# A change to a kernel

A Trainium2 kernel in raw Bass for eight cores. Each change is traced through the code before it is run; then its result is given, and at the end why.

## The inputs

From the reference program:

~~~python
kernel_name = 'mk_conv_preact_d1_conv_nchw64_92bac9'
_drawn_inputs = setup_inputs
def setup_inputs(seed: int = 0):
    np.random.seed(seed)
    _w = jnp.asarray
    def _rec_inputs():
        import jax
        import jax.numpy as jnp
        _gk = jax.random.key(seed)
        x = -0.000125 + 0.9999 * jax.random.normal(jax.random.fold_in(_gk, 1), (8, 64, 256, 256), jnp.float32)
        return x
    x = _rec_inputs()
    def _L0_conv_setup():
        import jax, jax.numpy as jnp
        import numpy as np
        P = 4
        key = jax.random.key(seed)
        k = jax.random.split(key, 6)
        B, C, H, W, HID = (8, 64, 256, 256, 256)
        return {'x': jax.random.normal(k[0], (B, C, H, W), dtype=jnp.float32), 'w1': jax.random.normal(k[1], (HID, C), dtype=jnp.float32) * 0.05, 'b1': jax.random.normal(k[2], (HID,), dtype=jnp.float32) * 0.05, 'w2': jax.random.normal(k[3], (C, HID), dtype=jnp.float32) * 0.05, 'b2': jax.random.normal(k[4], (C,), dtype=jnp.float32) * 0.05, 'cweight': jax.random.normal(k[5], (P, P // 2 + 1, C, 2), dtype=jnp.float32)}
    _L0_conv_all = _L0_conv_setup()
    _L0_conv_in = {k: v for k, v in _L0_conv_all.items() if k in ('w1', 'b1', 'w2', 'b2', 'cweight', )}
    del _L0_conv_all
    return {
        "x": x,
        "L0_conv_w1": _L0_conv_in["w1"],
        "L0_conv_b1": _L0_conv_in["b1"],
        "L0_conv_w2": _L0_conv_in["w2"],
        "L0_conv_b2": _L0_conv_in["b2"],
        "L0_conv_cweight": _L0_conv_in["cweight"],
    }
def setup_inputs(seed=0):
    import zlib
    import numpy as np
    out = dict(_drawn_inputs(seed))
    spreads = {}
    factors = {}
    for name, (base, spread) in spreads.items():
        noise = np.random.default_rng([zlib.crc32(name.encode()), seed]).standard_normal(out[name].shape)
        drawn = base * np.exp(spread * noise) if base else spread * noise
        out[name] = jnp.asarray(drawn.astype(out[name].dtype))
    for name, factor in factors.items():
        out[name] = (out[name] * factor).astype(out[name].dtype)
    return out
~~~

## The kernel

This version passes the check below.

~~~python
from contextlib import ExitStack
import numpy as np
import concourse.bass as bass
from concourse import mybir
F32 = mybir.dt.float32
F32R = mybir.dt.float32r
ALU = mybir.AluOpType
ACT = mybir.ActivationFunctionType
B, C, H, W, HID = 8, 64, 256, 256, 256
CORES = B
PATCH = 4
POS = PATCH * PATCH
EPS = 1e-5
P = 128
SETS = HID // C
NI = 2
CW = 512
CHUNKS = H // PATCH
SQ = 32
BLK = CW // SQ
CH, CL = C // SQ, SQ
QUARTERS = P // SQ
BATCHES = (32, 16)
BURSTS = [(sum(BATCHES[:b]), chunks, cl, CW // (chunks * BLK)) for b, chunks in enumerate(BATCHES)
          for cl in range(0, CL, QUARTERS * CW // (chunks * BLK))]
IN_BURSTS = len(BURSTS) * NI
SMALL = 8
N = SMALL * BLK
HALVES = 2
PART = 2 * CW // N
SMALLS = [(first, cl) for first in range(sum(BATCHES), CHUNKS, SMALL) for cl in range(0, CL, PART)]
GROUPS = IN_BURSTS + len(SMALLS)
LAST = GROUPS - 1
FIRST_LAST = LAST + 1 - CL // PART
EVERY = CHUNKS // GROUPS
RING = 4
SUMS = 8
BURST_PAIRS = range(16, 28)
STAT = 6
FREQS = PATCH * (PATCH // 2 + 1) * 2 * 2
SEL = CH * 2
PARTS = (HID, SETS * C, SETS, 1, SEL, CL, P, POS)
TRIPLE = 3
HALF_CHUNK = STAT // TRIPLE
MARKS = (32, 48, 56)
PIECES = [4] * 15 + [2, 1, 1]
LOADS = [(sum(PIECES[:n]), chunks) for n, chunks in enumerate(PIECES)]
PACED = 24
IDLE = 2
IDLE_MEAN = 3
IDLE_CENTRED = 1
STEPS = 2
TWO = 2
COUPLES = CHUNKS // TWO
AHEAD = 2
LAG = 2
Y_IN_Z = range(1, 16, 2)
KEPT = 6
IN_FLIGHT = 4
def filter_tables():
    alpha = np.zeros((CH, FREQS, NI, CH, POS, 2))
    beta = np.zeros((CH, FREQS, POS))
    r, s = np.divmod(np.arange(POS), PATCH)
    f = 0
    for u in range(PATCH):
        for v in range(PATCH // 2 + 1):
            angle = 2 * np.pi * (u * r + v * s) / PATCH
            k = (2 if v == 1 else 1) / POS
            cos, sin = np.round(np.cos(angle)), np.round(np.sin(angle))
            for one, two in ((cos, cos), (sin, sin), (-cos, sin), (sin, cos)):
                for ch in range(CH):
                    alpha[ch, f, :, ch] = k * one[None, :, None]
                    beta[ch, f] = two
                f += 1
    return alpha.reshape(CH * FREQS, P), beta.reshape(CH * FREQS, POS)
def selections():
    _, ch, _, p = np.indices((NI, CH, POS, 2)).reshape(4, P)
    return np.stack([(ch == a) & (p == b) for a in range(CH) for b in range(2)], axis=1)
def program(nc, x, xo, smalls, out):
    ctx = ExitStack()
    with ctx:
        def sb(name, shape, dt=F32):
            return ctx.enter_context(nc.sbuf_tensor(name, shape, dt))
        def ps(name, shape):
            return ctx.enter_context(nc.psum_tensor(name, shape, F32))
        def sem(name):
            return ctx.enter_context(nc.semaphore(name))
        image = sb("image", [P, CHUNKS, CW])
        hid = sb("hid", [P, KEPT, NI, CW])
        ysb = sb("ysb", [P, 2, TWO, CW])
        sums = sb("sums", [P, RING, CH, CW])
        wconv = sb("wconv", [P, CL, C])
        small = sb("small", [P, sum(PARTS)])
        w1scaled = sb("w1scaled", [P, HID])
        scaled = sb("scaled", [CH * FREQS, CL, POS])
        stats = sb("stats", [P, CHUNKS * HALF_CHUNK, TRIPLE])
        members = sb("members", [P, NI * 2, TRIPLE])
        group = sb("group", [P, 2])
        early = sb("early", [P, 2])
        nmean = sb("nmean", [P, 1])
        var = sb("var", [P, 1])
        rstd = sb("rstd", [P, 1])
        nhalf = sb("nhalf", [P, 1])
        spare = sb("spare", [P, 1])
        ends = [sum(PARTS[:n + 1]) for n in range(len(PARTS))]
        w1, w2, b1, b2, sel, cw, alpha, beta = (small[:, e - n:e] for e, n in zip(ends, PARTS))
        w2 = w2.rearrange("p (s c) -> p s c", s=SETS)
        cw, alpha, beta = (t[0:CH * FREQS] for t in (cw, alpha, beta))
        hps = ps("hps", [P, 2, NI, CW])
        yps = ps("yps", [P, TWO, CW])
        zps = ps("zps", [P, NI, CW])
        small_in = sem("small_in")
        x_in = [sem(f"x_in{n}") for n in range(IN_FLIGHT)]
        xo_in = [sem(f"xo_in{n}") for n in range(SUMS)]
        x_out = [sem(f"x_out{n}") for n in range(SUMS)]
        scaled_ready = sem("scaled_ready")
        taps_ready = sem("taps_ready")
        wconv_ready = sem("wconv_ready")
        counted = sem("counted")
        nmean_ready = sem("nmean_ready")
        var_ready = sem("var_ready")
        rstd_ready = sem("rstd_ready")
        nhalf_ready = sem("nhalf_ready")
        centred = sem("centred")
        w1_scaled = sem("w1_scaled")
        mm1_done = sem("mm1_done")
        gelu_done = sem("gelu_done")
        mm2_done = sem("mm2_done")
        ycopied = sem("ycopied")
        transposed = sem("transposed")
        z_ready = sem("z_ready")
        z_added = sem("z_added")
        def turned(c):
            return image[:, c].rearrange("p (l b) -> p b l", b=BLK)
        def channel(first, chunks, l, rows):
            return image[rows, first:first + chunks, l * BLK:(l + 1) * BLK]
        def h_of(u):
            return zps[:] if u == LAG else hps[:, (u if u < LAG else u - 1) % 2]
        def y_of(j):
            return zps[:] if j in Y_IN_Z else yps[:]
        def z_of(n):
            if n < IN_BURSTS:
                return (yps, zps)[n % NI][:]
            return (hps[:, 0], hps[:, 1], yps[:], zps[:])[n - FIRST_LAST] if n >= FIRST_LAST else zps[:]
        def sum_of(n):
            first = (n - IN_BURSTS) * EVERY
            return sums[:, n % RING] if n < IN_BURSTS else image[:, first:first + EVERY]
        block = ctx.enter_context(nc.Block())
        @block.sync
        def _(sp):
            def load(piece):
                first, chunks = LOADS[piece]
                of = slice(first, first + chunks)
                sp.dma_start(image[:, of], x[:, of]).then_inc(x_in[piece % IN_FLIGHT], 16)
            def load_sums(n):
                sp.dma_start(sum_of(n), xo[:, n]).then_inc(xo_in[n % SUMS], 16)
            for piece in range(IN_FLIGHT):
                load(piece)
            for piece in range(IN_FLIGHT, len(LOADS)):
                sp.wait_ge(x_in[piece % IN_FLIGHT], 16 * (piece // IN_FLIGHT))
                load(piece)
            for n in range(RING):
                load_sums(n)
            for n in range(LAST):
                sp.wait_ge(z_added, n + 1)
                sp.dma_start(out[:, n], sum_of(n)).then_inc(x_out[n % SUMS], 16)
                if 1 <= n <= IN_BURSTS - RING:
                    sp.wait_ge(x_out[(n - 1) % SUMS], 16 * ((n - 1) // SUMS + 1))
                    load_sums(n - 1 + RING)
                if IN_BURSTS - SUMS <= n < GROUPS - SUMS:
                    load_sums(n + SUMS)
            for ch in range(CH):
                sp.wait_ge(z_added, LAST + 1 + ch)
                sp.dma_start(out[:, LAST, ch], sum_of(LAST)[:, ch]).then_inc(x_out[LAST % SUMS], 16)
            for k in range(SUMS):
                sp.wait_ge(x_out[k], 16 * ((LAST + 1) // SUMS + (CH - 1 if k == LAST % SUMS else 0)))
        @block.gpsimd
        def _(pool):
            pool.wait_ge(small_in, 16)
            nc.gpsimd.tensor_tensor(scaled[:], cw.unsqueeze(2).broadcast_to([CH * FREQS, CL, POS]),
                                    beta.unsqueeze(1).broadcast_to([CH * FREQS, CL, POS]),
                                    ALU.mult).then_inc(scaled_ready, 1)
            pool.wait_ge(nhalf_ready, 1)
            pool.wait_ge(var_ready, 1)
            nc.gpsimd.tensor_tensor(rstd[:], var[:], nhalf[:], ALU.pow).then_inc(rstd_ready, 1)
        @block.scalar
        def _(act):
            def gelu(u):
                act.wait_ge(mm1_done, u + 1)
                nc.scalar.activation(hid[:, u % KEPT], h_of(u), ACT.Gelu,
                                     bias=b1[:, u % SETS:u % SETS + 1]).then_inc(gelu_done, 1)
            def copy_y(j):
                act.wait_ge(mm2_done, j + 1)
                if j >= 2:
                    act.wait_ge(transposed, TWO * (j - 1))
                if j < COUPLES - 1:
                    nc.scalar.activation(ysb[:, j % 2], y_of(j), ACT.Identity,
                                         bias=b2[:, 0:1]).then_inc(ycopied, TWO)
                else:
                    for a in range(TWO):
                        nc.scalar.activation(ysb[:, j % 2, a], yps[:, a], ACT.Identity,
                                             bias=b2[:, 0:1]).then_inc(ycopied, 1)
            act.dma_start(small[:], smalls).then_inc(small_in, 16)
            act.wait_ge(nhalf_ready, 1)
            nc.scalar.activation(spare[:], nhalf[:], ACT.Gelu)
            act.wait_ge(small_in, 16)
            act.wait_ge(taps_ready, 1)
            taps = zps[:, 0].rearrange("p (l o) -> p l o", o=POS)
            places = wconv[:].rearrange("p l (a o q) -> p a q l o", a=CH, o=POS)
            for n in range(SEL):
                last = nc.scalar.activation(places[:, n // 2, n % 2], taps, ACT.Copy, scale=sel[:, n:n + 1])
            last.then_inc(wconv_ready, 1)
            for u in range(LAG):
                gelu(u)
            for u in range(LAG, SETS * (BURST_PAIRS[0] + 1) + LAG):
                gelu(u)
                j, s = divmod(u - LAG, SETS)
                if s == SETS - 1:
                    copy_y(j)
            for j in BURST_PAIRS:
                for u in range(SETS * j + 6, SETS * j + 10):
                    gelu(u)
                copy_y(j + 1)
            for u in range(SETS * BURST_PAIRS[-1] + 10, COUPLES * SETS + LAG):
                if u < COUPLES * SETS:
                    gelu(u)
                j, s = divmod(u - LAG, SETS)
                if s == SETS - 1:
                    copy_y(j)
        @block.vector
        def _(dve):
            V = nc.vector
            def gather(out, first, chunks):
                behind = HALF_CHUNK * (first + chunks)
                from_ = HALF_CHUNK * first - (1 if first else 0)
                dve.drain()
                done = V.bn_aggr(out, stats[:, from_:behind].rearrange("p u s -> p (u s)"))
                if first + chunks == CHUNKS:
                    done.then_inc(counted, 1)
                dve.drain()
            def condense(first, mark):
                gather(early[:], first, mark - first)
                triple = stats[:, HALF_CHUNK * mark - 1]
                V.memset(triple[:, 0:1], mark * CW)
                V.tensor_copy(triple[:, 1:2], early[:, 0:1])
                V.tensor_scalar(triple[:, 2:3], early[:, 1:2], mark * CW, None, ALU.mult)
            def moments():
                gather(members[:, 0, 1:], MARKS[-1], CHUNKS - MARKS[-1])
                V.tensor_copy(members[0:C, 1], members[C:P, 0])
                V.tensor_copy(members[C:P, 1], members[0:C, 0])
                dve.drain()
                V.stream_shuffle(members[:, NI:], members[:, 0:NI],
                                 [m ^ 1 for m in range(32)]).then_inc(counted, 1)
                dve.drain()
                V.bn_aggr(group[:], members[:].rearrange("p u s -> p (u s)"))
                dve.drain()
                V.tensor_scalar(var[:], group[:, 1:2], EPS, None, ALU.add).then_inc(var_ready, 1)
                V.tensor_scalar(nmean[:], group[:, 0:1], -1.0, None, ALU.mult).then_inc(nmean_ready, 1)
            def centre(j):
                for c in range(TWO * j, TWO * j + TWO):
                    V.tensor_scalar(image[:, c], image[:, c], nmean[:], None, ALU.add).then_inc(centred, 1)
            def transpose(j, a):
                dve.wait_ge(ycopied, TWO * j + a + 1)
                V.transpose(turned(TWO * j + a), ysb[:, j % 2, a]).then_inc(transposed, 1)
            def add_x(n):
                dve.wait_ge(z_ready, n // NI + 1 if n < IN_BURSTS else n + 1 - IN_BURSTS // NI)
                dve.wait_ge(xo_in[n % SUMS], 16 * (n // SUMS + 1))
                part = sum_of(n)
                if n < LAST:
                    V.tensor_tensor(part, z_of(n), part, ALU.add).then_inc(z_added, 1)
                else:
                    for i in range(NI):
                        V.tensor_tensor(part[:, i], z_of(n)[:, i], part[:, i], ALU.add).then_inc(z_added, 1)
            V.memset(nhalf[:], -0.5).then_inc(nhalf_ready, 1)
            V.memset(members[:, :, 0:1], 1.0)
            for piece, (first, chunks) in enumerate(LOADS):
                if first in MARKS:
                    condense(max((0, *(m for m in MARKS if m < first))), first)
                dve.wait_ge(x_in[piece % IN_FLIGHT], 16 * (piece // IN_FLIGHT + 1))
                for c in range(first, first + chunks):
                    done = V.bn_stats(stats[:, HALF_CHUNK * c:HALF_CHUNK * (c + 1)], image[:, c])
                    if c >= CHUNKS - PACED:
                        done.then_inc(counted, 1)
            moments()
            dve.wait_ge(nmean_ready, 1)
            centre(0)
            dve.wait_ge(rstd_ready, 1)
            V.tensor_scalar(w1scaled[:, 0:C], w1[:, 0:C], rstd[:], None, ALU.mult).then_inc(w1_scaled, 1)
            V.tensor_scalar(w1scaled[:, C:], w1[:, C:], rstd[:], None, ALU.mult).then_inc(w1_scaled, 1)
            for j in range(1, AHEAD):
                centre(j)
            for j in range(COUPLES):
                n = IN_BURSTS + j - BURST_PAIRS[-1] - 2
                if IN_BURSTS <= n:
                    add_x(n)
                if j + AHEAD < COUPLES:
                    centre(j + AHEAD)
                transpose(j, 0)
                if j in BURST_PAIRS:
                    k = BURST_PAIRS.index(j)
                    add_x(NI * k)
                    add_x(NI * k + 1)
                transpose(j, 1)
            for n in range(FIRST_LAST - 1, GROUPS):
                add_x(n)
        @block.tensor
        def _(pe):
            T = nc.tensor
            def tiles():
                for i in range(NI):
                    for a in range(TWO):
                        h = i if a == 0 else 1 - i
                        yield a, i, h, slice(i * C, (i + 1) * C), slice(h * C, (h + 1) * C)
            def mm1(u):
                j, s = divmod(u, SETS)
                if s == 0:
                    pe.wait_ge(centred, TWO * (j + 1))
                if u < 2:
                    pe.wait_ge(w1_scaled, u + 1)
                if u > LAG:
                    pe.wait_ge(gelu_done, u - (2 if u <= 2 * LAG else 1))
                h = h_of(u)
                for a, i, _, own, there in tiles():
                    last = T.matmul(h[there, i], w1scaled[own, s * C:(s + 1) * C], image[own, TWO * j + a],
                                    start=True, stop=True)
                last.then_inc(mm1_done, 1)
            def mm2(u):
                j, s = divmod(u, SETS)
                pe.wait_ge(gelu_done, u + 1)
                if j > 1 and s == 0:
                    pe.wait_ge(ycopied, TWO * (j if j > Y_IN_Z[-1] + 1 else j - 1))
                if j - 1 in BURST_PAIRS and s == 0:
                    pe.wait_ge(z_added, NI * BURST_PAIRS.index(j - 1) + 1)
                y = y_of(j)
                for a, i, h, own, there in tiles():
                    last = T.matmul(y[own, h], w2[there, s], hid[there, u % KEPT, i],
                                    start=s == 0, stop=s == SETS - 1)
                if s == SETS - 1:
                    last.then_inc(mm2_done, 1)
            def convolve_burst(k, j):
                first, chunks, cl, fours = BURSTS[k]
                n = chunks * BLK
                pe.wait_ge(transposed, first + chunks)
                pe.wait_ge(ycopied, TWO * (j + 1))
                if k:
                    pe.wait_ge(z_added, NI * k)
                for m in range(fours):
                    for q in range(QUARTERS):
                        l = cl + m * QUARTERS + q
                        for row in range(QUARTERS):
                            i, ch = divmod(row, CH)
                            rows = slice(row * SQ, (row + 1) * SQ)
                            last = T.matmul(z_of(NI * k + i)[q * SQ:(q + 1) * SQ, ch, m * n:(m + 1) * n],
                                            wconv[rows, l, ch * SQ:(ch + 1) * SQ],
                                            channel(first, chunks, l, rows), start=True, stop=True)
                last.then_inc(z_ready, 1)
            def convolve(n):
                first, cl = SMALLS[n - IN_BURSTS]
                pe.wait_ge(transposed, first + SMALL)
                if n < FIRST_LAST:
                    pe.wait_ge(z_added, n)
                if n == LAST:
                    pe.wait_ge(z_added, FIRST_LAST)
                for j in range(PART):
                    m, h = divmod(j, HALVES)
                    for i in range(NI):
                        rows = slice(i * C, (i + 1) * C)
                        last = T.matmul(z_of(n)[h * C:(h + 1) * C, i, m * N:(m + 1) * N], wconv[rows, cl + j],
                                        channel(first, SMALL, cl + j, rows), start=True, stop=True)
                last.then_inc(z_ready, 1)
            pe.wait_ge(small_in, 16)
            pe.wait_ge(scaled_ready, 1)
            T.matmul(zps[:, 0], alpha, scaled[:].rearrange("p l o -> p (l o)"),
                     start=True, stop=True).then_inc(taps_ready, 1)
            def idle(products):
                for _ in range(products):
                    T.matmul(hps[:, 0, 0, 0:P], wconv[:, 0:2].rearrange("p l c -> p (l c)"),
                             wconv[:, 2:4].rearrange("p l c -> p (l c)"), start=True, stop=True)
            pe.wait_ge(wconv_ready, 1)
            for c in range(PACED):
                pe.wait_ge(counted, c + 1)
                idle(IDLE)
            for step in range(STEPS):
                pe.wait_ge(counted, PACED + step + 1)
                idle(IDLE)
            pe.wait_ge(nmean_ready, 1)
            idle(IDLE_MEAN)
            for c in range(TWO):
                pe.wait_ge(centred, c + 1)
                idle(IDLE_CENTRED)
            for u in range(LAG):
                mm1(u)
            for u in range(LAG, SETS * (BURST_PAIRS[0] + 1) + LAG):
                mm1(u)
                mm2(u - LAG)
            for j in BURST_PAIRS:
                first = SETS * j + 6
                mm1(first)
                mm1(first + 1)
                convolve_burst(BURST_PAIRS.index(j), j)
                mm1(first + 2)
                mm1(first + 3)
                for v in range(SETS * (j + 1), SETS * (j + 2)):
                    mm2(v)
            n = IN_BURSTS
            convolve(n)
            for u in range(SETS * BURST_PAIRS[-1] + 10, COUPLES * SETS + LAG):
                if u < COUPLES * SETS:
                    mm1(u)
                mm2(u - LAG)
                if (u - LAG) % SETS == SETS - 1:
                    n += 1
                    convolve(n)
            pe.wait_ge(ycopied, CHUNKS)
            for n in range(FIRST_LAST, GROUPS):
                convolve(n)
def kernel(x, L0_conv_w1, L0_conv_b1, L0_conv_w2, L0_conv_b2, L0_conv_cweight):
    import concourse.bacc as bacc
    from concourse.bass_utils import run_bass_kernel_spmd
    w1t = np.asarray(L0_conv_w1).T
    alphas, betas = filter_tables()
    by_freq = np.asarray(L0_conv_cweight).reshape(PATCH, PATCH // 2 + 1, CH, CL, 2).transpose(2, 0, 1, 4, 3)
    small = [
        np.concatenate([w1t] * NI),
        np.concatenate([np.asarray(L0_conv_w2).T.reshape(SETS, C, C).transpose(1, 0, 2).reshape(C, SETS * C)] * NI),
        np.concatenate([np.asarray(L0_conv_b1).reshape(SETS, C).T] * NI),
        np.concatenate([np.asarray(L0_conv_b2)] * NI)[:, None],
        selections(),
        np.repeat(by_freq.reshape(CH * FREQS // 2, CL), 2, axis=0),
        alphas,
        betas,
    ]
    smalls = np.zeros((P, sum(PARTS)), np.float32)
    for n, a in enumerate(small):
        smalls[:len(a), sum(PARTS[:n]):sum(PARTS[:n + 1])] = a
    tiled = np.asarray(x).reshape(B, CH, CL, CHUNKS, PATCH, NI, BLK, 2, PATCH)
    placed = tiled.transpose(0, 5, 1, 2, 3, 6, 4, 8, 7).reshape(B, P, CHUNKS, CW)
    crossed = tiled.copy()
    crossed[:, :, :, :, :, 1] = tiled[:, :, :, np.arange(CHUNKS) ^ 1][:, :, :, :, :, 1]
    onto = np.empty((B, P, GROUPS, CH, CW), np.float32)
    for k, (first, chunks, cl, fours) in enumerate(BURSTS):
        part = crossed[:, :, cl:cl + QUARTERS * fours, first:first + chunks]
        part = part.reshape(B, CH, fours, QUARTERS, chunks, PATCH, NI, BLK, 2, PATCH)
        onto[:, :, NI * k:NI * (k + 1)] = part.transpose(0, 3, 5, 9, 8, 6, 1, 2, 4, 7).reshape(B, P, NI, CH, CW)
    for n, (first, cl) in enumerate(SMALLS, IN_BURSTS):
        part = crossed[:, :, cl:cl + PART, first:first + SMALL]
        part = part.reshape(B, CH, PART // HALVES, HALVES, SMALL, PATCH, NI, BLK, 2, PATCH)
        onto[:, :, n] = part.transpose(0, 3, 1, 5, 9, 8, 6, 2, 4, 7).reshape(B, P, NI, CW)
    maps = [{"x": np.ascontiguousarray(placed[b]), "xo": np.ascontiguousarray(onto[b]), "smalls": smalls} for b in range(B)]
    nc = bacc.Bacc("TRN2", target_bir_lowering=False, num_devices=CORES)
    args = [nc.dram_tensor(name, a.shape, mybir.dt.from_np(a.dtype), kind="ExternalInput").ap()
            for name, a in maps[0].items()]
    out = nc.dram_tensor("out", (P, GROUPS, CH, CW), F32, kind="ExternalOutput").ap()
    program(nc, *args, out)
    result = run_bass_kernel_spmd(nc, maps, core_ids=list(range(CORES)))
    sums = np.stack([core["out"] for core in result.results])
    crossed = np.empty_like(tiled)
    for k, (first, chunks, cl, fours) in enumerate(BURSTS):
        part = sums[:, :, NI * k:NI * (k + 1)].reshape(B, QUARTERS, PATCH, PATCH, 2, NI, CH, fours, chunks, BLK)
        crossed[:, :, cl:cl + QUARTERS * fours, first:first + chunks] = part.transpose(
            0, 6, 7, 1, 8, 2, 5, 9, 4, 3).reshape(B, CH, QUARTERS * fours, chunks, PATCH, NI, BLK, 2, PATCH)
    for n, (first, cl) in enumerate(SMALLS, IN_BURSTS):
        part = sums[:, :, n].reshape(B, HALVES, CH, PATCH, PATCH, 2, NI, PART // HALVES, SMALL, BLK)
        crossed[:, :, cl:cl + PART, first:first + SMALL] = part.transpose(
            0, 2, 7, 1, 8, 3, 6, 9, 5, 4).reshape(B, CH, PART, SMALL, PATCH, NI, BLK, 2, PATCH)
    result = crossed.copy()
    result[:, :, :, :, :, 1] = crossed[:, :, :, np.arange(CHUNKS) ^ 1][:, :, :, :, :, 1]
    return result.reshape(B, C, H, W)
~~~

## The check

Each version is built for the chip and then run in the instruction-level simulator with its race detector on. The run must end, and the outputs must be finite and agree with the reference within bounds. A version can fail by a data race, a semaphore race, a deadlock, NaN or inf, wrong values, a read of memory that it has not written, or a refusal by the build. The simulator fills memory that was never written with NaN and refuses most reads of bytes that still belong to an earlier tile.

## Change 1, to the kernel above

~~~diff
--- before.py
+++ after.py
@@ -161,19 +161,11 @@
                 load(piece)
             for n in range(RING):
                 load_sums(n)
-            for n in range(LAST):
-                sp.wait_ge(z_added, n + 1)
-                sp.dma_start(out[:, n], sum_of(n)).then_inc(x_out[n % SUMS], 16)
-                if 1 <= n <= IN_BURSTS - RING:
-                    sp.wait_ge(x_out[(n - 1) % SUMS], 16 * ((n - 1) // SUMS + 1))
-                    load_sums(n - 1 + RING)
-                if IN_BURSTS - SUMS <= n < GROUPS - SUMS:
-                    load_sums(n + SUMS)
-            for ch in range(CH):
-                sp.wait_ge(z_added, LAST + 1 + ch)
-                sp.dma_start(out[:, LAST, ch], sum_of(LAST)[:, ch]).then_inc(x_out[LAST % SUMS], 16)
-            for k in range(SUMS):
-                sp.wait_ge(x_out[k], 16 * ((LAST + 1) // SUMS + (CH - 1 if k == LAST % SUMS else 0)))
+            for n in range(IN_BURSTS - RING):
+                sp.wait_ge(x_out[n % SUMS], 16 * (n // SUMS + 1))
+                load_sums(n + RING)
+                if n + RING >= IN_BURSTS - SUMS:
+                    load_sums(n + RING + SUMS)
         @block.gpsimd
         def _(pool):
             pool.wait_ge(small_in, 16)
@@ -183,6 +175,14 @@
             pool.wait_ge(nhalf_ready, 1)
             pool.wait_ge(var_ready, 1)
             nc.gpsimd.tensor_tensor(rstd[:], var[:], nhalf[:], ALU.pow).then_inc(rstd_ready, 1)
+            for n in range(LAST):
+                pool.wait_ge(z_added, n + 1)
+                pool.dma_start(out[:, n], sum_of(n)).then_inc(x_out[n % SUMS], 16)
+            for ch in range(CH):
+                pool.wait_ge(z_added, LAST + 1 + ch)
+                pool.dma_start(out[:, LAST, ch], sum_of(LAST)[:, ch]).then_inc(x_out[LAST % SUMS], 16)
+            for k in range(SUMS):
+                pool.wait_ge(x_out[k], 16 * ((LAST + 1) // SUMS + (CH - 1 if k == LAST % SUMS else 0)))
         @block.scalar
         def _(act):
             def gelu(u):
~~~

### Trace

1. The hunks in order.
- Hunk 1 (`block.sync`): removes the stores of `out`, the `z_added` waits and the final `x_out` waits. It leaves a loop over `IN_BURSTS - RING` trips that waits on `x_out`, loads `n + RING` and sometimes also loads `n + RING + SUMS`. It touches `sums`, `image`, `xo_in` and `x_out`.
- Hunk 2 (`block.gpsimd`): adds the removed stores and waits after the `pow`. It touches `z_added`, `x_out`, `sums`, `image` and `out`.

2. Constants. `BLK` = 16. A burst over 32 chunks covers 4 values of `cl`, giving 8 bursts. A burst over 16 chunks covers 8 values, giving 4 bursts. So there are 12 bursts and `IN_BURSTS` = 24. `SMALLS` has 2 × 4 = 8 entries, so `GROUPS` = 32, `LAST` = 31, `FIRST_LAST` = 28 and `EVERY` = 2. `sum_of(24)` is `image[:, 0:2]`, `sum_of(25)` is `image[:, 2:4]`, and `sum_of(31)` is `image[:, 14:16]`.

3. Are all groups still loaded, once each? The prologue loads 0 to 3. The new loop has n = 0..19 and `load_sums(n + RING)` gives 4..23. `n + RING >= IN_BURSTS - SUMS` means n >= 12, and `load_sums(n + RING + SUMS)` then gives 24..31. The set is complete; the question is when each load is issued.

4. Ring reuse in `sums`. Trip n = 0 waits `x_out[0] >= 16` and loads 4 into slot 0, which store 0 has read. Trip n = 7 waits `x_out[7] >= 16` and loads 11 into slot 3, read by store 7. Trip n = 19 waits `x_out[3] >= 48` and loads 23 into slot 3. The slot is the one group n held each time, and the awaited count includes store n. Reuse of the ring is ordered, provided the `x_out` counts are unambiguous.

5. Can `x_out[n % SUMS]` be filled by store n + 8 before the sync wait for store n? Store n + 8 needs `z_added >= n + 9`, hence `add_x(n + 8)`. For n + 8 <= 23 that add waits for load n + 8, issued in trip n + 4, after the wait of trip n. For store 24 and later, the Vector queue runs `add_x(23)` first, and load 23 leaves only in trip 19, after the last sync wait. No ambiguity there. The closing waits on gpsimd ask for 64 on seven semaphores and 16 × (4 + 1) = 80 on `x_out[7]`, which equals everything posted.

6. Gpsimd itself. `rstd` is issued before any store, so `rstd_ready` does not wait on the stores. Each store waits `z_added >= n + 1`, and the last group waits 32 and 33, matching the two increments of the `else` branch in `add_x`. Source and destination are SBUF and DRAM with the same dtype, legal for a software-generated DMA. Nothing forms a cycle: loads follow stores, stores follow adds, and adds need only loads up to their own index.

7. Now the moved loads into `image`. Formerly `load_sums(n + SUMS)` followed `sp.wait_ge(z_added, n + 1)` with n from 16, so load 24 was issued after `z_added >= 17`. Group 16 belongs to burst 8, and bursts 0..7, the ones that read chunks 0..31, had then finished. Now load 24 is issued in trip 12, after `x_out[4] >= 32`. That proves store 12 complete, hence `z_added >= 13`. Group 12 belongs to burst 12 // 2 = 6.

8. Does anything still read chunks 0 and 1 after burst 6? `BURSTS[7]` is first = 0, chunks = 32, cl = 28, fours = 1. It reads `channel(first, chunks, l, rows)`, that is `image[rows, 0:32, l * 16:(l + 1) * 16]` for l = 28..31, so columns 448..511 of chunks 0..31. Load 24 writes all 512 columns of chunks 0 and 1 on all partitions. The bytes overlap.

9. Is burst 7 ordered before load 24 by another path? Burst 7 waits `transposed >= 32`, `ycopied`, and `pe.wait_ge(z_added, NI * k)` = 14. It is issued in the pair j = 23, after `add_x(13)`, whereas load 24 needs only store 12. Its completion raises `z_ready` to 8, which leads to `add_x(14)` and `z_added` 15; trip 12 does not wait on that. In the other direction, burst 7 waits on no `xo_in`. So the DMA write and the TensorE reads are unordered both ways.

10. Trip 13 repeats it: `x_out[5] >= 32` proves store 13, again burst 6, and load 25 writes chunks 2 and 3, also read by burst 7. Trip 14 waits for store 14, which follows burst 7's `z_ready`, so loads 26 and later are safe against the bursts of the first batch. Chunks 0..15 are outside the second batch (32..47) and the smalls (48..63).

11. The semaphores of these loads. In trip 12, load 16 and load 24 are issued back to back, and both add 16 to `xo_in[0]`, since 16 % 8 = 24 % 8 = 0. `add_x(16)` waits `xo_in[0] >= 48`, from a base of 32 after loads 0 and 8. The Trainium skill's DMA page states that two DMAs in flight sharing one semaphore let such a count be filled partly by the later one's early engine completions, and that DMAs from one queue do not complete in order. So 48 can be reached with load 16 incomplete. The same holds for pairs 17/25 up to 23/31. This is a true semaphore race.

12. Which is met first? Burst 7 runs in pair j = 23. The Vector engine reaches the `xo_in[0] >= 48` wait in `add_x(16)` in pair j = 24, and only after `z_ready >= 9`, from burst 8, which follows burst 7 on the TensorE queue. By then the conflict over chunks 0 and 1 can already have been met. Load 24 might land later than that wait, but even then its write would be unordered with burst 7's reads.

13. Weighing. The stores on gpsimd, the ring reuse and the `x_out` counts close. Two faults remain, both from loading 24..31 four groups earlier. The unordered overwrite of `image[:, 0:4]` against burst 7's reads exists on every schedule and involves the earlier instruction; the shared `xo_in` count comes second. Wrong values could follow from either, but the race detector is expected to stop the run first. The forecast is a data race on `image`, with the semaphore race as the nearest alternative.

Verdict before the run: it fails with a data race (chance of passing: 3 in 100).

### Result

The version failed with a data race.

~~~text
RaceCondition: Single-core race (core 0)
READ(image) without proper synchronization with prior op WRITE(image) that updates xo_in0 to 64, but this READ only waited on xo_in0 >= 32. The prior op is SDMA packets on HWDGE queue of SP (qSPDynamicHW) engines 0,1,2,3,4,5,6,7,8,9,10,11,12,13,14,15 (#35 on engine 0).
Prior Instruction I-114 :  SP DMACopy out=[dt.float32@image_set:[[32768, 128], [1, 1024]]] in=[dt.float32@xo_set+24576:[[32768, 128], [1, 1024]]] queue=qSPDynamicHW mode=Copy oob_is_err=True cce_op=AluOpType.bypass single_packet=False ant_dge_precooked=True  update:S[xo_in0]+=16
Current Instruction I-2248 :  PE Matmult wait:S[z_added]>=14 out=[dt.float32@yps_set:[[1024, 32], [1, 512]]] in=[dt.float32@image_set+448:[[32768, 32], [512, 32], [1, 16]], dt.float32@wconv_set+1792:[[2048, 32], [1, 32]]] start_tensor_calc=True stop_tensor_calc=True tile_size=(32, 32) tile_position=(0, 0) 
~~~

## Trying a fix

Steps 7 to 9 found this: I-114 is load 24 (`xo_set+24576`, `xo_in0` to 64), and I-2248 is burst 7 (`z_added` >= 14, `image_set+448`). Each load `n + SUMS` must follow store `n`; that placement also closes step 11's shared counts.

~~~diff
--- before.py
+++ after.py
@@ -162,9 +162,10 @@
             for n in range(RING):
                 load_sums(n)
-            for n in range(IN_BURSTS - RING):
+            for n in range(IN_BURSTS):
                 sp.wait_ge(x_out[n % SUMS], 16 * (n // SUMS + 1))
-                load_sums(n + RING)
-                if n + RING >= IN_BURSTS - SUMS:
-                    load_sums(n + RING + SUMS)
+                if n < IN_BURSTS - RING:
+                    load_sums(n + RING)
+                if n >= IN_BURSTS - SUMS:
+                    load_sums(n + SUMS)
         @block.gpsimd
         def _(pool):
~~~

Load 24 now follows store 16, hence `z_added` >= 17 and burst 7; `add_x(16)` has also passed its `xo_in[0]` wait. Loads 4 to 23 and 24 to 31 each occur once. The new waits for stores 20 to 23 could meet later increments, but stores 28 to 31 need loads issued after those waits. No cycle appears; a hidden fault in the Pool stores is the remaining, small risk. Chance of passing: 94 in 100.

The patched version passed the check.

The run confirms that the patched order satisfies the check; the patched version was not run on a chip. The patch cures the fault and leaves the stores on Pool. The sentence that each load "must follow store `n`" is stronger than needed: the original kernel issued these loads after `z_added >= n + 1`, without waiting for store `n` to complete. Loads 24 to 31 give up that overlap with the end of stores 16 to 23.

## Why change 1 failed

A load may overwrite `image` only behind the last reader of those chunks. The original sync loop supplied this with `sp.wait_ge(z_added, n + 1)` before `load_sums(n + SUMS)`, with n from 16, which puts load 24 behind all eight bursts of the first batch.

On a chip nothing orders the DMA after those reads either: if it lands early, the convolution multiplies `xo` data in place of transposed values. Harm is possible and depends on timing; not run.

The trace in hindsight. The forecast was right, by the right cause. Steps 7 to 9 decided it and hold.

Step 10's second pair, load 25 with chunks 2 and 3, follows from the code; the message prints only the pair on `xo_in0`.

The second fault, loads 16 and 24 in flight on one `xo_in` count, stands in the failing code and was not reported. The patched version lacks it: load 24 there follows store 16, so load 16 has landed.

The result settles which fault the check reports first. The closed ring and store counts of steps 4 to 6 are supported by the patched version, which keeps those stores.

To carry over. When stores and prefetching loads are split between two queues, recompute for each load which completed store it now follows, and check that every reader of its destination, here burst 7, the last to read chunks 0 to 31 of `image`, is ordered before the load, through that store or through another wait.
